# A change to a kernel

A Trainium2 kernel in raw Bass. Each change is traced through the code before it is run; then its result is given, and at the end why.

## The inputs

From the reference program:

~~~python
kernel_name = 'mk_vit_tower_cls_d2_tok_img1024_r4_02f7ba'
~~~

The reference program's inputs, by name, type and shape:

~~~text
x: float32 [64, 64, 64, 3]
cls_tok: float32 [1, 1, 256]
L0_tok_W: float32 [768, 256]
L0_attn_W_qkv: float32 [768, 256]
L0_attn_b_qkv: float32 [768]
L0_attn_W_out: float32 [256, 256]
L0_attn_b_out: float32 [256]
L0_ffn_in_proj_w: float32 [768, 256]
L0_ffn_in_proj_b: float32 [768]
L0_ffn_out_proj_w: float32 [256, 256]
L0_ffn_out_proj_b: float32 [256]
L0_ffn_gate_w: float32 [8, 256]
L0_ffn_gate_b: float32 [8]
L0_ffn_expert_w: float32 [8, 256, 256]
L0_ffn_expert_b: float32 [8, 256]
L0_ffn_ln1_w: float32 [256]
L0_ffn_ln1_b: float32 [256]
L0_ffn_ln2_w: float32 [256]
L0_ffn_ln2_b: float32 [256]
L1_attn_w_gate: float32 [256, 4]
L1_attn_w_q: float32 [256, 128]
L1_attn_w_k: float32 [4, 256, 128]
L1_attn_w_v: float32 [4, 256, 256]
L1_attn_w_gk1: float32 [4, 256, 16]
L1_attn_w_gk2: float32 [4, 16, 128]
L1_attn_b_gk: float32 [4, 128]
L1_attn_w_ks: float32 [256, 128]
L1_attn_w_vs: float32 [256, 256]
L1_attn_w_gk1s: float32 [256, 16]
L1_attn_w_gk2s: float32 [16, 128]
L1_attn_b_gks: float32 [128]
L1_attn_w_g: float32 [256, 256]
L1_attn_w_o: float32 [256, 256]
L1_attn_norm_w: float32 [64]
L1_ffn_Wr: float32 [256, 8]
L1_ffn_Wg: float32 [8, 256, 512]
L1_ffn_Wu: float32 [8, 256, 512]
L1_ffn_Wd: float32 [8, 512, 256]
L1_ffn_Sg: float32 [256, 512]
L1_ffn_Su: float32 [256, 512]
L1_ffn_Sd: float32 [512, 256]
~~~

## The kernel

This version passes the check below. Parts that the changes do not touch are left out, as marked.

~~~python
from contextlib import ExitStack
import concourse.bass as bass
from concourse import mybir
F32 = mybir.dt.float32
BF16 = mybir.dt.bfloat16
U32 = mybir.dt.uint32
ALU = mybir.AluOpType
ACT = mybir.ActivationFunctionType
AX = mybir.AxisListType
B, PATCHES, S = 64, 16, 17
E = 256
KC = E // 128
FEAT = 768
FC = FEAT // 128
SEQS = 7
TOK = SEQS * S
GROUPS = -(-B // SEQS)
PAIRS = GROUPS // 2
LAST_TOK = (B - (GROUPS - 1) * SEQS) * S
H0, D0 = 16, 16
NE0 = 8
H1, DK, DV = 4, 32, 64
MEM, CAP, LOW = 4, 9, 16
SLOT = 64
PAIRM = MEM // 2
NE1, FF = 8, 512
EPS = 1e-5
FAR = -1e30
GATE_NORM = 16.0
QSCALE1 = float(DK) ** -0.5
DM = MEM * CAP * SLOT
DALL = DM + S * TOK
M_PARTS = [range(3 * p, 3 * p + 3) for p in range(CAP // 3)]
S_PARTS = [range(0, 9), range(9, S)]
MP, SP = len(M_PARTS), len(S_PARTS)
FILL_V, FILL_A = 96, 96
TILES = (2 * B * S + NE1 * 127) // 128
FULL = -(-B * S // 128)
EW = 2 * KC * FF + (FF // 128) * E
PACKS = {
    "tok": [("w_tok", FC * E), ("cls", E), ("is_cls", TOK)],
    "l0": [("wqk0", KC * 2 * E), ("wv0", KC * E), ("wo0", KC * E), ("bqk0", 4), ("bv0", E), ("bo0", E),
           ("headmask", 8),
           ("wqk1", KC * 2 * E), ("wv1", KC * E), ("wo1", KC * E), ("bqk1", 4), ("bv1", E), ("bo1", E),
           ("rope_cos", E), ("rope_sin", 128)],
    "l0f": [("w_gate0", KC * NE0), ("b_gate0", NE0), ("w_exp0", KC * NE0 * E), ("b_exp0", E),
            ("ln1_w", E), ("ln1_b", E), ("ln2_w", E), ("ln2_b", E)],
    "l1": [("w_gate1", KC * MEM), ("w_g", KC * E), ("wq", KC * 128), ("wks", KC * 128), ("wvs", KC * E),
           ("wgk1s", KC * LOW), ("wgk2s", 128), ("wk", KC * MEM * 128), ("wv", KC * MEM * E),
           ("wgk1", KC * MEM * LOW), ("wgk2", MEM * 128), ("bgk", MEM + 1), ("w_o", KC * E),
           ("norm_w", E), ("upto", TOK), ("same", TOK), ("seq9", 1), ("iota64", SLOT), ("keep", MEM * SLOT + TOK),
           ("hsel", FILL_A), ("bmask9", SEQS), ("bmask17", SEQS),
# ... lines 53 to 56 left out
WIDTH = {k: sum(w for _, w in v) for k, v in PACKS.items()}
SLOTS = 1 + NE1
ARENA = {"l0": WIDTH["l0"], "l0f": WIDTH["l0f"], "tok": WIDTH["tok"], "patches": 2 * FC * TOK, "area0": DALL,
         "l1": WIDTH["l1"]}
EARLY = sum(w for k, w in ARENA.items() if k != "l1") // EW
SHARED = B * S // 128 + (B * S % 128 > 0)
FIRST = 5
UNROLL = 4
assert TILES % UNROLL == 0
def view(ap, off, *dims):
    return bass.AP(ap.tensor, ap.offset + off, [list(ap.ap[0])] + [list(d) for d in dims])
FRONT_AT = (-1, 6.4, 17, 31.3, 41.2, 51.2, 56.2, 66.2, 79.7)
class Steps:
    def __init__(self, eng, sem):
        self.eng, self.sem, self.n = eng, sem, 0
    def mark(self, ins):
        ins.then_inc(self.sem, 1)
        self.n += 1
    def wait(self):
        self.eng.wait_ge(self.sem, self.n)
    def end(self):
        self.wait()
        self.eng.sem_clear(self.sem)
def weave(*halves):
    due = [[next(h, None), n, h] for n, h in enumerate(halves)]
    due = [d for d in due if d[0] is not None]
    while due:
        due.sort(key=lambda d: d[:2])
        at = next(due[0][2], None)
        if at is None:
            due.pop(0)
        else:
            due[0][0] = at
def in_turn(*parts):
    for p in parts:
        yield from p
def placed(half):
    for at in half:
        n = min(max(int(at // 10), 0), len(FRONT_AT) - 2)
        yield FRONT_AT[n] + (at - 10 * n) * (FRONT_AT[n + 1] - FRONT_AT[n]) / 10
def all_groups(eng, begin, front, back):
    weave(in_turn(begin(0, 0)))
    weave(placed(front(0, 0)), in_turn(begin(1, 0)))
    with eng.Fori(0, PAIRS - 1) as i:
        weave(in_turn(back(0, i), begin(0, i + 1)), placed(front(1, i)))
        weave(in_turn(back(1, i), begin(1, i + 1)), placed(front(0, i + 1)))
    weave(back(0, PAIRS - 1), placed(front(1, PAIRS - 1)))
    weave(back(1, PAIRS - 1))
def tower_kernel(nc, xp_d, packs_d, masks_d, experts_d, x_d, xs_d, y_d, ysh_d, out_d):
    with ExitStack() as ctx, ExitStack() as phase1:
        def keep(name, shape, dt=F32):
            return ctx.enter_context(nc.sbuf_tensor(name, shape, dt))
        def sb(name, shape, dt=F32):
            return phase1.enter_context(nc.sbuf_tensor(name, shape, dt))
        def sem(name):
            return ctx.enter_context(nc.semaphore(name))
        PS = [ctx.enter_context(nc.psum_tensor(f"ps{u}", [128, 4, 512], F32)) for u in (0, 1)]
# ... lines 114 to 122 left out
        C = {}
# ... lines 124 to 128 left out
        masks = sb("masks", [128, 2 * TOK + 128], BF16)
        identb = masks[:, 2 * TOK:]
# ... lines 131 to 133 left out
        def two(name, shape, dt=F32):
            return [sb(f"{name}{u}", shape, dt) for u in (0, 1)]
# ... lines 136 to 158 left out
        c0, c1, cw = two("c0", [128, 8]), two("c1", [128, 8]), two("cw", [128, 8])
        p12, rp = two("p12", [128, 1]), two("rp", [128, 1])
        rt, w2, t9, s1, vd, code = (two(n, [128, 4]) for n in ("rt", "w2", "t9", "s1", "vd", "code"))
        ms, mse, rs4 = (two(n, [128, 4]) for n in ("ms", "mse", "rs4"))
        U = [pack["area0"], sb("area", [128, DALL])]
        SC = H0 * TOK
        dA = [U[u][:, 0:SC] for u in (0, 1)]
        kPT = [U[u][:, SC:2 * SC] for u in (0, 1)]
        qT = [U[u][:, 2 * SC:2 * SC + 2 * TOK] for u in (0, 1)]
        kT = [U[u][:, 2 * SC + 2 * TOK:2 * SC + 4 * TOK] for u in (0, 1)]
        o = [U[u][:, 2 * SC:2 * SC + E] for u in (0, 1)]
        rr = [U[u][:, SC:SC + E] for u in (0, 1)]
        rq = [U[u][:, SC + E:SC + 2 * E] for u in (0, 1)]
        acc = [U[u][:, 0:E] for u in (0, 1)]
        NZ = MEM * SLOT + TOK
        xg = [U[u][:, 0:512] for u in (0, 1)]
        z1M = [U[u][:, 512:768] for u in (0, 1)]
        z1S = [U[u][:, 768:768 + TOK] for u in (0, 1)]
        OH = [U[u][:, 1024:1280] for u in (0, 1)]
# ... lines 178 to 188 left out
        landed = {k: sem(f"landed_{k}") for k in [*PACKS, "masks"]}
# ... lines 190 to 194 left out
        own_f = {e: sem(f"{e}_front_step") for e in ("dve", "pool")}
        own_b = {e: sem(f"{e}_back_step") for e in ("dve", "pool", "act")}
        stats, rstd_ready, norm = (
            {"a": sem(f"{n}_begin"), "f": sem(f"{n}_front"), "b": sem(f"{n}_back")} for n in (
                "stats", "rstd_ready", "norm"))
        turned, turn_copied = ({"a": sem(f"{n}_begin"), "f": sem(f"{n}_front"), "b": sem(f"{n}_back")} for n in (
            "turned", "turn_copied"))
        projected, gate, logits, softmaxed = ({"f": sem(f"{n}_front"), "b": sem(f"{n}_back")} for n in (
            "projected", "gate", "logits", "softmaxed"))
        qkv, qk_copied, km_pool, km_dve, v_copied = ([sem(f"{n}_{k}") for k in (0, 1)] for n in (
            "qkv", "qk_copied", "km_pool", "km_dve", "v_copied"))
        (scores, maxed, exped, p_turned, pt_act, pt_dve, av, attended,
         res_ready, roped, experts, exp_read, c_ready, c_turned, c_copied, bias_ready) = (sem(n) for n in (
            "scores", "maxed", "exped", "p_turned", "pt_act",
            "pt_dve", "av", "attended", "res_ready", "roped", "experts", "exp_read", "c_ready", "c_turned",
            "c_copied", "bias_ready"))
        (g_prod, sh_prod, vs_prod, sh_copied, routed, counted, onehot, weighted, gathered, xg_copied, oh_turned,
         oh_copied, z1_prod, z1_copied, qm_prod, qm_copied, vm_prod, z2_prod, zabs, lned, sig_in, sig_out,
         summed_up, exponents, sh_exponents, dexped_m, mem_prod, sh_pairs, a_prod, a_spread, om_prod, om_copied, o_prod, gated,
         rms_ms, rms_ready, gs_ready, gs_scaled, g_copied) = (sem(n) for n in (
# ... lines 215 to 219 left out
        def tokens(u, i):
            return LAST_TOK if isinstance(i, int) and (u, i) == (1, PAIRS - 1) else TOK
        def nth(i, k, per_half, u):
            return i * (2 * per_half) + (u * per_half + k + 1)
        LNF, LNB, TF, TC, TB = 2, 2, 5, 5, 3
        ROOTS = 4
        UU = (0, 1)
# ... lines 227 to 229 left out
        def _(sp):
            sp.dma_start(pack["route"][:], packs_d["route"]).then_inc(landed["route"], 16)
            sp.dma_start(pack["tok"], packs_d["tok"]).then_inc(landed["tok"], 16)
            for u in UU:
                sp.dma_start(xp[u], xp_d[u]).then_inc(x_landed[u], 16)
            sp.dma_start(masks[:], masks_d).then_inc(landed["masks"], 16)
            for k in ("l0", "l0f", "l1"):
                sp.dma_start(pack[k], packs_d[k]).then_inc(landed[k], 16)
            sp.wait_ge(pool_ready, 1)
            for j in range(TILES):
                sp.dma_start(xs_d[j * 128:(j + 1) * 128, :], zeros[:]).then_inc(cleared, 16)
            def store_inputs(i, u):
                sp.wait_ge(norm["b"], nth(i, 1, LNB, u))
                sp.dma_start(x_d[bass.ds((2 * i + u) * TOK, TOK), :], xn[u][:TOK, :]).then_inc(x_stored[u], 16)
# ... lines 244 to 258 left out
        def _(pe):
            mm, tp = nc.tensor.matmul, nc.tensor.transpose
            pe.wait_ge(landed["route"], 16)
            pe.wait_ge(landed["tok"], 16)
            def turn(u, tk, half, blocks, bank=3):
                for c, s in enumerate(blocks):
                    last = tp(PS[u][:, bank, c * TOK:c * TOK + tk], s, C["turner"][:tk, :tk])
                last.then_inc(turned[half], 1)
            def chunks(x, tk, n=KC):
                return [x[:tk, c * 128:(c + 1) * 128] for c in range(n)]
            def rows_product(u, tk, bank, w, n, lo=0):
                for c in range(KC):
                    last = mm(PS[u][:tk, bank, lo:lo + n], xT[u][:, c * TOK:c * TOK + tk],
                              w[:, c * n:(c + 1) * n], start=(c == 0), stop=(c == KC - 1))
                return last
            def v_product(u, tk, k):
                rows_product(u, tk, 2, C[f"wv{k}"], E).then_inc(qkv[k], 1)
            def qk_products(u, tk, k):
                for j in (2, 3, 0, 1):
                    for c in range(KC):
                        w = C[f"wqk{k}"][:, c * 2 * E + j * 128:c * 2 * E + (j + 1) * 128]
                        last = mm(PS[u][:, j // 2, (j % 2) * TOK:(j % 2) * TOK + tk], w,
                                  xT[u][:, (2 * k + c) * TOK:(2 * k + c) * TOK + tk], start=(c == 0), stop=(c == KC - 1))
                    if j % 2:
                        last.then_inc(qkv[k], 1)
            def begin(u, i):
                yield 62
                pe.wait_ge(x_landed[u], i * 16 + 16)
                mm(PS[u][:TOK, 2, 0:E], C["is_cls"][0:1, :], C["cls"][0:1, :], start=True, stop=False)
                for c in range(FC):
                    last = mm(PS[u][:TOK, 2, 0:E], xp[u][:, c * TOK:(c + 1) * TOK], C["w_tok"][:, c * E:(c + 1) * E],
                              start=False, stop=(c == FC - 1))
                last.then_inc(tok_used[u], 1)
                yield 71
                pe.wait_ge(norm["a"], nth(i, 0, 1, u))
                turn(u, TOK, "a", chunks(xn[u], TOK))
                yield 69.5
                pe.wait_ge(turn_copied["a"], nth(i, 0, 1, u))
                yield 69.5
                pe.wait_ge(landed["l0"], 16)
                qk_products(u, TOK, 0)
                yield 72
                v_product(u, TOK, 0)
            def front(u, i):
                tk = tokens(u, i)
                for k in (0, 1):
# ... lines 305 to 309 left out
                        yield 26
                        pe.wait_ge(roped, nth(i, 0, 1, u))
                        turn(u, tk, "f", chunks(rr[u], tk), bank=0)
                        yield 25
                        pe.wait_ge(turn_copied["f"], nth(i, 1, TC, u))
                        v_product(u, tk, 1)
                        yield 28.5
                        pe.wait_ge(turn_copied["f"], nth(i, 2, TC, u))
                        qk_products(u, tk, 1)
                    for hf in (0, 1):
                        for b in (2 * hf, 2 * hf + 1):
                            yield 7 + z + b
                            if b == 0:
                                pe.wait_ge(landed["masks"], 16)
                                pe.wait_ge(qk_copied[k], nth(i, 2, 3, u))
                                pe.wait_ge(km_dve[k], nth(i, 0, 1, u))
                            if b == 2:
                                pe.wait_ge(km_pool[k], nth(i, 0, 1, u))
                                pe.wait_ge(v_copied[k], nth(i, 0, 1, u))
                            mm(view(PS[u][:tk, b, :], 0, [TOK, 4], [1, tk]), identb[:tk, :tk],
                               view(masks[:tk], k * TOK, [0, 4], [1, tk]), start=True, stop=False)
                            mm(view(PS[u][:tk, b, :], 0, [TOK, 4], [1, tk]), qT[u][:, (b // 2) * TOK:(b // 2) * TOK + tk],
                               view(kPT[u], b * 4 * TOK, [TOK, 4], [1, tk]), start=False, stop=True).then_inc(scores, 1)
                    for hf in (0, 1):
                        yield 14 + z + 2.5 * hf
                        for hd in range(8 * hf, 8 * hf + 8):
                            if hd % 4 == 0:
                                pe.wait_ge(exped, nth(i, 4 * k + hd // 4, 8, u))
                            last = tp(PS[u][:tk, hd // 4, (hd % 4) * TOK:(hd % 4) * TOK + tk],
                                      dA[u][:tk, hd * TOK:hd * TOK + tk], C["turner"][:tk, :tk])
                        last.then_inc(p_turned, 1)
                    W = D0 + 1
# ... lines 342 to 360 left out
                yield 59.5
                pe.wait_ge(landed["l0f"], 16)
                pe.wait_ge(turn_copied["f"], nth(i, 4, TC, u))
                rows_product(u, tk, 0, C["w_gate0"], NE0).then_inc(gate["f"], 1)
                for j in range(4):
# ... lines 366 to 373 left out
                    if j == 2:
# ... lines 375 to 378 left out
                        pe.wait_ge(c_copied, nth(i, 0, 1, u))
                        mm(PS[u][:tk, 0, 256:512], cT[u][:NE0, :tk], C["b_exp0"][:NE0, :], start=True, stop=True).then_inc(bias_ready, 1)
            def back(u, i):
                tk = tokens(u, i)
# ... lines 383 to 385 left out
                yield 2.5
                pe.wait_ge(landed["l1"], 16)
                pe.wait_ge(turn_copied["b"], nth(i, 0, TB, u))
                x0 = [xT[u][:, c * TOK:(c + 1) * TOK] for c in range(KC)]
# ... lines 390 to 400 left out
                mm(PS[u][:tk, 0, 8:8 + MEM], C["upto"][:tk, :tk], rt[u][:tk, :], start=True, stop=True)
                mm(PS[u][:tk, 0, 12:12 + MEM], C["same"][:tk, :tk], rt[u][:tk, :], start=True, stop=True).then_inc(counted, 1)
                yield 9
                pe.wait_ge(onehot, nth(i, 0, 1, u))
# ... lines 405 to 432 left out
                for m in range(MEM):
                    mm(PS[u][:, 3, m * SLOT:(m + 1) * SLOT], C["wgk2"][:LOW, m * 128:(m + 1) * 128], z1M[u][:LOW, m * SLOT:(m + 1) * SLOT], start=True, stop=True)
                mm(PS[u][:, 3, 256:256 + TOK], C["wgk2s"][:LOW, :], z1S[u][:LOW, :], start=True, stop=True).then_inc(z2_prod, 1)
                yield 12
                for m in range(MEM):
# ... lines 438 to 495 left out
        def _(act):
            A = nc.scalar.activation
            nc.scalar.preload_act_table_set("natural_log_exp_and_others")
            act.wait_ge(landed["l0"], 16)
            def copy_turn(u, half, value, bank=3, to=0):
                act.wait_ge(turned[half], value)
                return A(xT[u][:, to * TOK:(to + 2) * TOK], PS[u][:, bank, 0:2 * TOK], ACT.Copy)
            def softmax_exp(u, tk, half, value, n, dst):
                act.wait_ge(logits[half], value)
                A(dst[u][:tk, 0:n], d8[u][:tk, 0:n], ACT.Exp, accum_out=ssum[u][:tk, :]).then_inc(softmaxed[half], 1)
            def copy_qk(u, tk, i, k, at):
                for half in (0, 1):
                    yield at + 1.5 * half
                    act.wait_ge(qkv[k], nth(i, k + half, 3, u))
                    for n in (0, 1):
                        last = A((kT, qT)[half][u][:, n * TOK:n * TOK + tk], PS[u][:, 1 - half, n * TOK:n * TOK + tk],
                                 ACT.Identity, bias=C[f"bqk{k}"][:, 2 * (1 - half) + n:2 * (1 - half) + n + 1])
                        if half == 0 or n == 1:
                            last.then_inc(qk_copied[k], 1)
            def begin(u, i):
                yield 69
                copy_turn(u, "a", nth(i, 0, 1, u)).then_inc(turn_copied["a"], 1)
                yield from copy_qk(u, TOK, i, 0, 71.5)
            def front(u, i):
                tk = tokens(u, i)
                for k in (0, 1):
                    z = 35 * k - 7
                    if k == 1:
                        yield 25
                        copy_turn(u, "f", nth(i, 1, TF, u)).then_inc(turn_copied["f"], 1)
                        yield 26.5
                        copy_turn(u, "f", nth(i, 2, TF, u), bank=0, to=2).then_inc(turn_copied["f"], 1)
                        yield from copy_qk(u, tk, i, 1, 35.5)
                    for b in range(4):
                        yield 10.5 + z + 1.1 * b
                        act.wait_ge(maxed, nth(i, 4 * k + b, 8, u))
                        for hd in range(4 * b, 4 * b + 4):
                            last = A(dA[u][:tk, hd * TOK:hd * TOK + tk], PS[u][:tk, hd // 4, (hd % 4) * TOK:(hd % 4) * TOK + tk],
                                     ACT.Exp, scale=float(D0) ** -0.5, bias=mxh[u][:tk, hd:hd + 1])
                        last.then_inc(exped, 1)
                    yield 14.5 + z
                    act.wait_ge(p_turned, nth(i, 2 * k, 4, u))
                    turned_heads = [512, 2], [TOK, 4], [1, tk]
                    A(view(kPT[u][:tk], 0, [4 * TOK, 2], [TOK, 4], [1, tk]), view(PS[u][:tk, 0, :], 0, *turned_heads), ACT.Copy).then_inc(pt_act, 1)
                    yield 26 + z
                    copy_turn(u, "f", nth(i, 3 * k, TF, u)).then_inc(turn_copied["f"], 1)
                yield 59
                copy_turn(u, "f", nth(i, 4, TF, u)).then_inc(turn_copied["f"], 1)
                yield 61
                softmax_exp(u, tk, "f", nth(i, 0, 1, u), NE0, pr)
                yield 65.5
                act.wait_ge(c_turned, nth(i, 0, 1, u))
                A(cT[u][:NE0, :], PS[u][:NE0, 0, 128:128 + TOK], ACT.Copy).then_inc(c_copied, 1)
            def back(u, i):
                tk = tokens(u, i)
                own = Steps(act, own_b["act"])
                def sigmoid_parts(g, dst, at):
                    own.mark(A(dst, g, ACT.Abs))
                    own.wait()
                    own.mark(A(dst, dst, ACT.Exp, scale=-1.0))
                    own.wait()
                    A(dst, dst, ACT.Ln, bias=1.0).then_inc(sig_out, 1)
                    yield at + 2
                    act.wait_ge(sig_in, nth(i, 0, 1, u))
                    A(dst, dst, ACT.Exp).then_inc(sig_out, 1)
# ... lines 561 to 595 left out
                own.wait()
                A(az[u], az[u], ACT.Ln, bias=1.0).then_inc(lned, 1)
                yield 17.5
                act.wait_ge(vm_prod, nth(i, 0, 1, u))
# ... lines 600 to 623 left out
        def _(pool):
            G = nc.gpsimd
# ... lines 626 to 631 left out
            G.memset(zeros[:], 0.0)
            G.memset(Dp[:], FAR).then_inc(pool_ready, 1)
            for u in UU:
                pool.sem_inc(x_stored[u], 16)
            pool.sem_inc(dexped[1], SP)
            pool.wait_ge(pool_ready, 1)
            def inverse_root(u, tk, half, value):
                pool.wait_ge(stats[half], value)
                G.tensor_tensor(rstd[u][:tk, :], ve[u][:tk, :], roots[:tk, 0:1], ALU.pow).then_inc(rstd_ready[half], 1)
            def keys_by_head(u, tk, i, k, at):
                yield at
                pool.wait_ge(qk_copied[k], nth(i, 1, 3, u))
                G.tensor_tensor(view(kPT[u], 8 * TOK, [TOK, 8], [1, tk]), view(kT[u], TOK, [0, 8], [1, tk]),
                                view(C["headmask"], 0, [1, 8], [0, tk]), ALU.mult).then_inc(km_pool[k], 1)
            def begin(u, i):
                yield 67
                inverse_root(u, TOK, "a", nth(i, 0, 1, u))
                yield from keys_by_head(u, TOK, i, 0, 72.5)
            def front(u, i):
                tk = tokens(u, i)
                for k in (0, 1):
                    z = 35 * k - 7
                    yield (-7, 26)[k]
                    pool.wait_ge(landed["l0"], 16)
                    if k == 0:
                        pool.wait_ge(norm["a"], nth(i, 0, 1, u))
                    else:
                        pool.wait_ge(norm["f"], nth(i, 0, LNF, u))
                    G.tensor_tensor(hb[u][:tk, :], (h, xa)[k][u][:tk, :], C[f"bo{k}"][:tk, :], ALU.add).then_inc(res_ready, 1)
                    if k == 1:
                        yield from keys_by_head(u, tk, i, 1, 32)
                    yield 29.5 + z
                    inverse_root(u, tk, "f", nth(i, k, ROOTS, u))
                yield 74.5
                inverse_root(u, tk, "f", nth(i, 2, ROOTS, u))
                yield 77.5
                inverse_root(u, tk, "f", nth(i, 3, ROOTS, u))
            def back(u, i):
                tk = tokens(u, i)
                own = Steps(pool, own_b["pool"])
                seqs = tk // S
                yield 9
                pool.wait_ge(onehot, nth(i, 0, 1, u))
                G.tensor_tensor(view(OHw[u][:tk], 0, [SLOT, MEM], [1, SLOT]), view(OH[u][:tk], 0, [SLOT, MEM], [1, SLOT]),
                                view(w2[u][:tk], 0, [1, MEM], [0, SLOT]), ALU.mult).then_inc(weighted, 1)
                yield 18
                pool.wait_ge(summed_up, nth(i, 0, 1, u))
                pool.wait_ge(dexped[1 - u], (i + 1) * SP)
                for steps in S_PARTS:
                    for t in steps:
# ... lines 682 to 687 left out
                for p, steps in enumerate(S_PARTS):
                    yield (24, 28.5)[p]
                    pool.wait_ge(dexped[u], (i + u) * SP + p + 1)
                    e = view(U[u][:], DM + steps[0] * TOK, [TOK, len(steps)], [1, tk])
                    own.mark(G.tensor_tensor(e, e, view(kS[u][:], 0, [0, len(steps)], [1, tk]), ALU.mult))
# ... lines 693 to 696 left out
                yield 33
                pool.wait_ge(landed["l1"], 16)
                pool.wait_ge(gs_ready, nth(i, 0, 1, u))
                G.tensor_tensor(gs[u][:tk, :], gs[u][:tk, :], C["norm_w"][:tk, :], ALU.mult).then_inc(gs_scaled, 1)
                yield 52
                pool.wait_ge(rms_ms, nth(i, 0, 1, u))
                G.tensor_tensor(rs4[u][:tk, :], mse[u][:tk, :], roots[:tk, 0:4], ALU.pow).then_inc(rms_ready, 1)
                yield 58.2
# ... lines 705 to 708 left out
        def _(dve):
            V = nc.vector
            TT, TS, STT = V.tensor_tensor, V.tensor_scalar, V.scalar_tensor_tensor
            dve.wait_ge(pool_ready, 1)
            dve.wait_ge(landed["route"], 16)
            def statistics(own, u, tk, half, src):
                own.wait()
                own.mark(V.bn_stats(st[u][:tk, :], src[u][:tk, :]))
                own.wait()
                own.mark(V.bn_aggr(mv[u][:tk, :], st[u][:tk, :]))
                own.wait()
                TS(ve[u][:tk, :], mv[u][:tk, 1:2], EPS, None, ALU.add).then_inc(stats[half], 1)
            def normalize(u, tk, half, src, dst):
                TS(dst[u][:tk, :], src[u][:tk, :], mv[u][:tk, 0:1], rstd[u][:tk, :], ALU.subtract, ALU.mult).then_inc(norm[half], 1)
            def weighted_norm(own, u, tk, value, src, dst, w, b):
                own.wait()
                own.mark(STT(src[u][:tk, :], src[u][:tk, :], mv[u][:tk, 0:1], C[w][:tk, :], ALU.subtract, ALU.mult))
                own.wait()
                dve.wait_ge(rstd_ready["f"], value)
                return STT(dst[u][:tk, :], src[u][:tk, :], rstd[u][:tk, :], C[b][:tk, :], ALU.mult, ALU.add)
            def top_two(own, u, tk, half, value, n, p, at):
                own.wait()
                own.mark(V.tensor_reduce(mxs[u][:tk, :], lg[u][:tk, 0:n], AX.X, ALU.max))
                own.wait()
                TS(d8[u][:tk, 0:n], lg[u][:tk, 0:n], mxs[u][:tk, :], None, ALU.subtract).then_inc(logits[half], 1)
                yield at
                dve.wait_ge(softmaxed[half], value)
                own.mark(V.reciprocal(rsum[u][:tk, :], ssum[u][:tk, :]))
                own.wait()
                own.mark(TS(p[u][:tk, 0:n], p[u][:tk, 0:n], rsum[u][:tk, :], None, ALU.mult))
                own.wait()
                own.mark(V.max(mx8[u][:tk, :], p[u][:tk, :]))
                own.wait()
                own.mark(V.max_index(ix[u][:tk, :], mx8[u][:tk, :], p[u][:tk, :]))
                own.wait()
                own.mark(V.tensor_copy(ixf[u][:tk, :], ix[u][:tk, 0:2]))
                own.wait()
                if half == "f" or n == MEM:
                    STT(c0[u][:tk, 0:n], C["eight"][:tk, 0:n], ixf[u][:tk, 0:1], p[u][:tk, 0:n], ALU.is_equal, ALU.mult)
                    own.mark(STT(c1[u][:tk, 0:n], C["eight"][:tk, 0:n], ixf[u][:tk, 1:2], p[u][:tk, 0:n], ALU.is_equal, ALU.mult))
            def keys_by_head(u, tk, i, k, at):
                yield at
                dve.wait_ge(landed["l0"], 16)
                dve.wait_ge(qk_copied[k], nth(i, 0, 3, u))
                TT(view(kPT[u], 0, [TOK, 8], [1, tk]), view(kT[u], 0, [0, 8], [1, tk]),
                   view(C["headmask"], 0, [1, 8], [0, tk]), ALU.mult).then_inc(km_dve[k], 1)
            def copy_v(u, tk, i, k, at):
                yield at
                dve.wait_ge(qkv[k], nth(i, 2 - 2 * k, 3, u))
                TT(view(vS[u][:tk], 0, [D0 + 1, H0], [1, D0]), view(PS[u][:tk, 2, :], 0, [D0, H0], [1, D0]),
                   view(C[f"bv{k}"][:tk], 0, [D0, H0], [1, D0]), ALU.add).then_inc(v_copied[k], 1)
            def begin(u, i):
                own = Steps(dve, own_b["dve"])
                yield 65.5
                dve.wait_ge(tok_used[u], i + 1)
                own.mark(V.tensor_copy(h[u][:TOK, :], PS[u][:TOK, 2, 0:E]))
                statistics(own, u, TOK, "a", h)
                yield 67.5
                dve.wait_ge(rstd_ready["a"], nth(i, 0, 1, u))
                dve.wait_ge(x_stored[u], i * 16 + 16)
                normalize(u, TOK, "a", h, xn)
                own.end()
                yield from keys_by_head(u, TOK, i, 0, 72.5)
                yield from copy_v(u, TOK, i, 0, 73.5)
            def front(u, i):
                tk = tokens(u, i)
                own = Steps(dve, own_f["dve"])
                mark, wait = own.mark, own.wait
                for k in (0, 1):
                    z = 35 * k - 7
                    if k == 1:
                        yield from copy_v(u, tk, i, 1, 29)
                        yield from keys_by_head(u, tk, i, 1, 32.5)
                    for b in range(4):
                        yield 8.5 + z + 1.1 * b
                        dve.wait_ge(scores, nth(i, 4 * k + b, 8, u))
                        m = mxh[u][:tk, 4 * b:4 * b + 4]
                        mark(V.tensor_reduce(m, view(PS[u][:tk, b, :], 0, [TOK, 4], [1, tk]), AX.X, ALU.max))
                        wait()
                        TS(m, m, -float(D0) ** -0.5, None, ALU.mult).then_inc(maxed, 1)
                    yield 16.5 + z
                    dve.wait_ge(p_turned, nth(i, 2 * k + 1, 4, u))
# ... lines 791 to 796 left out
                    TT(view(o[u][:tk], 0, [D0, H0], [1, D0]), view(PS[u][:tk, 0, :], 0, [D0 + 1, H0], [1, D0]),
                       view(rden[u][:tk], 0, [1, H0], [0, D0]), ALU.mult).then_inc(attended, 1)
                    yield 28 + z
                    dve.wait_ge(projected["f"], nth(i, k, 2, u))
# ... lines 801 to 815 left out
                    else:
                        yield 58
                        dve.wait_ge(landed["l0f"], 16)
                        weighted_norm(own, u, tk, nth(i, 1, ROOTS, u), xn, xa, "ln1_w", "ln1_b").then_inc(norm["f"], 1)
                yield 59.5
# ... lines 821 to 853 left out
            def back(u, i):
# ... lines 855 to 858 left out
                def sigmoid(g, e, at):
                    yield at
                    dve.wait_ge(sig_out, nth(i, 0, 2, u))
                    STT(e, g, 0.0, e, ALU.min, ALU.subtract).then_inc(sig_in, 1)
                    yield at + 1.5
                    dve.wait_ge(sig_out, nth(i, 1, 2, u))
# ... lines 865 to 872 left out
                wait()
                STT(rt[u][:tk, :], C["eight"][:tk, 0:MEM], ixf[u][:tk, 1:2], t9[u][:tk, :], ALU.is_equal, ALU.add).then_inc(routed, 1)
                mark(TT(p12[u][:tk, :], mx8[u][:tk, 0:1], mx8[u][:tk, 1:2], ALU.add))
                wait()
# ... lines 877 to 880 left out
                yield 6.5
                dve.wait_ge(landed["l1"], 16)
                dve.wait_ge(counted, nth(i, 0, 1, u))
                mark(TS(t9[u][:tk, :], PS[u][:tk, 0, 12:16], -float(CAP), 0.0, ALU.add, ALU.max))
# ... lines 885 to 900 left out
                wait()
                STT(az[u], zz[u], -1.0, zz[u], ALU.mult, ALU.max).then_inc(zabs, 1)
                yield 17.5
                dve.wait_ge(lned, nth(i, 0, 1, u))
# ... lines 905 to 975 left out
def expert_phase(nc, ctx, PS, C, arena, w_landed, shared_landed, h_all, picked, out_stored, experts_d, x_d, xs_d, y_d, ysh_d, out_d):
    def sb(name, shape, dt=F32):
        return ctx.enter_context(nc.sbuf_tensor(name, shape, dt))
    def sem(name):
        return ctx.enter_context(nc.semaphore(name))
    GE = GROUPS * NE1
    rows = sb("token_rows", [128, 2 * GROUPS * E])
    oh = [sb(f"oh{k}", [128, GE]) for k in (0, 1)]
    both, tot, cum, incl, pos = (sb(n, [128, GE]) for n in ("both", "tot", "cum", "incl", "pos"))
# ... lines 985 to 1000 left out
    UU = (0, 1)
    ALL = SHARED + TILES
    LAST = FIRST + TILES
    EARLY_G = FIRST * 128 // TOK
    def stored(t):
        return (t // 2 + 2) * 16
    def loop_half(q, i):
        return i * (UNROLL // 2) + (FIRST + q) // 2
    def rows_of(g):
        return min(TOK, B * S - g * TOK)
# ... lines 1011 to 1013 left out
        def load(t, u, src):
            sp.wait_ge(r_turned, t - 1)
            sp.dma_start(xs[u][:], src).then_inc(row_landed[u], 16)
        def store(t, u, dst):
            sp.wait_ge(y_copied, t + 1)
            sp.dma_start(dst, y[u][:]).then_inc(y_stored[u], 16)
        def shared_rows(t):
            k = t if t < FIRST else t - TILES
            return slice(k * 128, (k + 1) * 128)
# ... lines 1023 to 1060 left out
    def _(pe):
        mm, tp = nc.tensor.matmul, nc.tensor.transpose
        pe.wait_ge(rout, 1)
        mm(PS[1][:TOK, 3, 0:GE], C["tri"][:TOK, :], both[:TOK, :], start=True, stop=True)
        mm(PS[1][:TOK, 3, GE:2 * GE], C["ones"][:TOK, :], both[:TOK, :], start=True, stop=True).then_inc(counts, 1)
        def turn_rows(u, landed):
            pe.wait_ge(row_landed[u], landed)
            tp(PS[u][:, 0, 0:128], xs[u][:, 0:128], C["turner"])
            tp(PS[u][:, 0, 128:256], xs[u][:, 128:256], C["turner"]).then_inc(r_turned, 1)
        def up(p, u, n, e_at):
            pe.wait_ge(r_copied, n)
            for c in range(KC):
                last = mm(PS[u][:, 1 + p, :], xsT[u][:, c * 128:(c + 1) * 128],
                          view(arena[:], e_at + (p * KC + c) * FF, [1, FF]), start=(c == 0), stop=(c == KC - 1))
            last.then_inc((gated, upped)[p], 1)
        def turn_inner(u, n):
            pe.wait_ge(inner, n)
            for c in range(4):
                last = tp(PS[u][:, 3, c * 128:(c + 1) * 128], hm[u][:, c * 128:(c + 1) * 128], C["turner"])
            last.then_inc(i_turned, 1)
        def down(u, n, e_at, rows_read=None):
            pe.wait_ge(i_copied, n)
            if rows_read is not None:
                pe.wait_ge(r_copied, rows_read)
            for c in range(4):
                last = mm(PS[u][:, 0, 256:512], hmT[u][:, c * 128:(c + 1) * 128],
                          view(arena[:], e_at + 2 * KC * FF + c * E, [1, E]), start=(c == 0), stop=(c == 3))
            last.then_inc(downed, 1)
        def expert_of(j):
            return pe.value_load(teu[0:1, bass.ds(j, 1)], min_val=0, max_val=NE1 * EW)
        def step(t, half, u, e_this, e_next, more):
            if e_next is not None:
                up(0, 1 - u, t + 2, e_next)
# ... lines 1094 to 1124 left out
    def _(act):
        A = nc.scalar.activation
        def abs_part(u, n):
            act.wait_ge(gated, n)
            A(eg[u][:], PS[u][:, 1, :], ACT.Abs).then_inc(astep, 1)
        def log_part(u, n):
            act.wait_ge(astep, 2 * n - 1)
            A(eg[u][:], eg[u][:], ACT.Exp, scale=-1.0).then_inc(astep, 1)
            act.wait_ge(astep, 2 * n)
            A(eg[u][:], eg[u][:], ACT.Ln, bias=1.0).then_inc(logged, 1)
        def sigmoid(u, n):
            act.wait_ge(lowered, n)
            A(eg[u][:], eg[u][:], ACT.Exp).then_inc(sigmoided, 1)
        def copy_inner(u, n):
            act.wait_ge(i_turned, n)
            A(hmT[u][:], PS[u][:, 3, :], ACT.Copy).then_inc(i_copied, 1)
        def copy_y(u, n, stored):
            act.wait_ge(downed, n)
            act.wait_ge(y_stored[u], stored)
            A(y[u][:], PS[u][:, 0, 256:512], ACT.Copy).then_inc(y_copied, 1)
        def step(t, half, u, more=True):
            if more:
                abs_part(1 - u, t + 2)
            copy_inner(u, t + 1)
            if more:
                log_part(1 - u, t + 2)
                sigmoid(1 - u, t + 2)
            copy_y(u, t + 1, half * 16 + 16)
        for g in range(GROUPS):
            act.dma_start(rows[:rows_of(g), g * E:(g + 1) * E], x_d[g * TOK:g * TOK + rows_of(g), :]).then_inc(x_back, 16)
        for e in range(EARLY, SLOTS):
            act.dma_start(arena[:, e * EW:(e + 1) * EW], experts_d[:, e * EW:(e + 1) * EW]).then_inc(w_landed, 16)
# ... lines 1157 to 1167 left out
    def _(pool):
        G = nc.gpsimd
        for u in UU:
            pool.sem_inc(y_stored[u], 16)
        pool.wait_ge(placed, 1)
        pool.wait_ge(x_back, GROUPS * 16)
        for k in (0, 1):
            for g in range(GROUPS):
                n = rows_of(g)
                G.indirect_dma_start(xs_d, bass.IndirectOffsetOnAxis(posu[:n, k * GROUPS + g:k * GROUPS + g + 1], 0),
                                     rows[:n, g * E:(g + 1) * E], None).then_inc(scattered, 16)
        for u in UU:
            pool.wait_ge(y_stored[u], stored(LAST - 1 - (LAST - 1 - u) % 2))
        for g in range(GROUPS):
            n = rows_of(g)
# ... lines 1183 to 1187 left out
    def _(dve):
        V = nc.vector
        TT, TS, STT = V.tensor_tensor, V.tensor_scalar, V.scalar_tensor_tensor
        n_steps = [0]
        def link(ins):
            ins.then_inc(dstep, 1)
            n_steps[0] += 1
            dve.wait_ge(dstep, n_steps[0])
        T = slice(0, TOK)
# ... lines 1197 to 1206 left out
        def copy_rows(u, n):
            dve.wait_ge(r_turned, n)
            V.tensor_copy(xsT[u][:], PS[u][:, 0, 0:256]).then_inc(r_copied, 1)
# ... lines 1210 to 1235 left out
        def lower(u, n):
            dve.wait_ge(logged, n)
            STT(eg[u][:], PS[u][:, 1, :], 0.0, eg[u][:], ALU.min, ALU.subtract).then_inc(lowered, 1)
        def products(u, n):
            dve.wait_ge(sigmoided, n)
            TT(eg[u][:], eg[u][:], PS[u][:, 1, :], ALU.mult).then_inc(dstep, 1)
            dve.wait_ge(upped, n)
            dve.wait_ge(dstep, n + own)
            TT(hm[u][:], eg[u][:], PS[u][:, 2, :], ALU.mult).then_inc(inner, 1)
        def step(t, u, rows_next, more=True):
            if rows_next:
                copy_rows(u, t + 3)
            if more:
                lower(1 - u, t + 2)
                products(1 - u, t + 2)
# ... lines 1251 to 1258 left out
        def weigh(g):
            n = rows_of(g)
            dve.wait_ge(fetched[g], 32)
            add = lambda k: STT(h_all[:n, g, :], rows[:n, (2 * g + k) * E:(2 * g + k + 1) * E], wgt[k][:n, g:g + 1], h_all[:n, g, :], ALU.mult, ALU.add)
            link(add(0))
            return add(1)
# ... lines 1265 to 1279 left out
def _pack_arrays(inp, np):
    f = np.float32
    def rows(w):
        k, n = w.shape
        return w.reshape(k // 128, 128, n).transpose(1, 0, 2).reshape(128, -1)
    def row(v, n=128):
        return np.broadcast_to(v.reshape(1, -1), (n, v.size))
    def col(v):
        return v.reshape(-1, 128).T
    tok = np.arange(TOK)
    seq, pos = tok // S, tok % S
    a = {}
    a["w_tok"] = rows(inp["L0_tok_W"])
    a["cls"] = inp["cls_tok"].reshape(1, E)
    a["is_cls"] = (pos == 0).astype(f)[None]
    w = inp["L0_attn_W_qkv"].reshape(H0, 3, D0, E)
    bq = inp["L0_attn_b_qkv"].reshape(H0, 3, D0)
    q, k, v = (w[:, j].reshape(E, E).T for j in range(3))
    a["wqk0"], a["wv0"] = rows(np.concatenate([q, k], 1)), rows(v)
    a["bqk0"] = np.concatenate([col(bq[:, 0].reshape(-1)), col(bq[:, 1].reshape(-1))], 1)
    a["bv0"] = row(bq[:, 2].reshape(-1))
    a["wo0"], a["bo0"] = rows(inp["L0_attn_W_out"].T), row(inp["L0_attn_b_out"])
    a["headmask"] = (np.arange(128)[:, None] // D0 == np.arange(8)[None]).astype(f)
    w, bb = inp["L0_ffn_in_proj_w"], inp["L0_ffn_in_proj_b"]
    a["wqk1"], a["wv1"] = rows(w[:2 * E].T), rows(w[2 * E:].T)
    a["bqk1"], a["bv1"] = col(bb[:2 * E]), row(bb[2 * E:])
    a["wo1"], a["bo1"] = rows(inp["L0_ffn_out_proj_w"].T), row(inp["L0_ffn_out_proj_b"])
    inv = (1.0 / 10000.0 ** (np.arange(0, D0, 2, dtype=f) / f(D0))).astype(f)
    ang = pos.astype(f)[:, None] * inv[None]
    a["rope_cos"] = np.tile(np.repeat(np.cos(ang), 2, axis=1), (1, H0))
    a["rope_sin"] = np.tile(np.sin(ang), (1, H0))
    a["w_gate0"], a["b_gate0"] = rows(inp["L0_ffn_gate_w"].T), row(inp["L0_ffn_gate_b"])
    a["w_exp0"] = rows(inp["L0_ffn_expert_w"].transpose(2, 0, 1).reshape(E, NE0 * E))
    a["b_exp0"] = inp["L0_ffn_expert_b"]
    for n in ("ln1_w", "ln1_b", "ln2_w", "ln2_b"):
# ... lines 1315 to 1323 left out
    a["w_o"], a["norm_w"] = rows(inp["L1_attn_w_o"]), row(np.tile(inp["L1_attn_norm_w"], H1))
    same = seq[:, None] == seq[None]
# ... lines 1326 to 1330 left out
    a["keep"] = row(np.concatenate([np.tile((slot % CAP != 0) & (slot < SEQS * CAP), MEM), pos != 0]).astype(f))
# ... lines 1332 to 1340 left out
    a["step_g"] = row(np.tile(np.arange(GROUPS) != 0, NE1).astype(f))
# ... lines 1342 to 1347 left out
        at = 0
# ... lines 1349 to 1354 left out
def kernel(**inputs):
# ... lines 1356 to 1366 left out
    same = tok[:, None] // S == tok[None] // S
    masks = np.zeros((128, 2 * TOK + 128), np.float32)
# ... lines 1369 to 1371 left out
    masks = masks.astype(ml_dtypes.bfloat16)
# ... lines 1373 to 1380 left out
    aps = {k: nc.dram_tensor(k, a.shape, mybir.dt.from_np(a.dtype), kind="ExternalInput").ap() for k, a in arrays.items()}
    out = nc.dram_tensor("out_0_dram", (B * S, E), F32, kind="ExternalOutput").ap()
    x_d = nc.dram_tensor("expert_in", (GROUPS * TOK, E), F32, kind="Internal").ap()
    xs_d = nc.dram_tensor("expert_rows", (TILES * 128, E), F32, kind="Internal").ap()
    ysh_d = nc.dram_tensor("shared_out", (SHARED * 128, E), F32, kind="Internal").ap()
    y_d = nc.dram_tensor("expert_out", (TILES * 128, E), F32, kind="Internal").ap()
# ... lines 1387 to 1390 left out
~~~

## The check

Each version is built for the chip and then run in the instruction-level simulator with its race detector on. The run must end, and the outputs must be finite and agree with the reference within bounds. A version can fail by a data race, a semaphore race, a deadlock, NaN or inf, wrong values, a read of memory that it has not written, or a refusal by the build. The simulator fills memory that was never written with NaN and refuses most reads of bytes that still belong to an earlier tile.

## Change 1, to the kernel above

~~~diff
--- before.py
+++ after.py
@@ -40,7 +40,7 @@
 PACKS = {
     "tok": [("w_tok", FC * E), ("cls", E), ("is_cls", TOK)],
     "l0": [("wqk0", KC * 2 * E), ("wv0", KC * E), ("wo0", KC * E), ("bqk0", 4), ("bv0", E), ("bo0", E),
-           ("headmask", 8),
+           ("headmask", 2),
            ("wqk1", KC * 2 * E), ("wv1", KC * E), ("wo1", KC * E), ("bqk1", 4), ("bv1", E), ("bo1", E),
            ("rope_cos", E), ("rope_sin", 128)],
     "l0f": [("w_gate0", KC * NE0), ("b_gate0", NE0), ("w_exp0", KC * NE0 * E), ("b_exp0", E),
@@ -165,7 +165,6 @@
         dA = [U[u][:, 0:SC] for u in (0, 1)]
         kPT = [U[u][:, SC:2 * SC] for u in (0, 1)]
         qT = [U[u][:, 2 * SC:2 * SC + 2 * TOK] for u in (0, 1)]
-        kT = [U[u][:, 2 * SC + 2 * TOK:2 * SC + 4 * TOK] for u in (0, 1)]
         o = [U[u][:, 2 * SC:2 * SC + E] for u in (0, 1)]
         rr = [U[u][:, SC:SC + E] for u in (0, 1)]
         rq = [U[u][:, SC + E:SC + 2 * E] for u in (0, 1)]
@@ -201,8 +200,8 @@
             "turned", "turn_copied"))
         projected, gate, logits, softmaxed = ({"f": sem(f"{n}_front"), "b": sem(f"{n}_back")} for n in (
             "projected", "gate", "logits", "softmaxed"))
-        qkv, qk_copied, km_pool, km_dve, v_copied = ([sem(f"{n}_{k}") for k in (0, 1)] for n in (
-            "qkv", "qk_copied", "km_pool", "km_dve", "v_copied"))
+        qkv, q_copied, k_split, v_copied = ([sem(f"{n}_{k}") for k in (0, 1)] for n in (
+            "qkv", "q_copied", "k_split", "v_copied"))
         (scores, maxed, exped, p_turned, pt_act, pt_dve, av, attended,
          res_ready, roped, experts, exp_read, c_ready, c_turned, c_copied, bias_ready) = (sem(n) for n in (
             "scores", "maxed", "exped", "p_turned", "pt_act",
@@ -316,20 +315,24 @@
                         yield 28.5
                         pe.wait_ge(turn_copied["f"], nth(i, 2, TC, u))
                         qk_products(u, tk, 1)
-                    for hf in (0, 1):
-                        for b in (2 * hf, 2 * hf + 1):
-                            yield 7 + z + b
-                            if b == 0:
-                                pe.wait_ge(landed["masks"], 16)
-                                pe.wait_ge(qk_copied[k], nth(i, 2, 3, u))
-                                pe.wait_ge(km_dve[k], nth(i, 0, 1, u))
-                            if b == 2:
-                                pe.wait_ge(km_pool[k], nth(i, 0, 1, u))
-                                pe.wait_ge(v_copied[k], nth(i, 0, 1, u))
-                            mm(view(PS[u][:tk, b, :], 0, [TOK, 4], [1, tk]), identb[:tk, :tk],
-                               view(masks[:tk], k * TOK, [0, 4], [1, tk]), start=True, stop=False)
-                            mm(view(PS[u][:tk, b, :], 0, [TOK, 4], [1, tk]), qT[u][:, (b // 2) * TOK:(b // 2) * TOK + tk],
-                               view(kPT[u], b * 4 * TOK, [TOK, 4], [1, tk]), start=False, stop=True).then_inc(scores, 1)
+                    yield 7 + z
+                    pe.wait_ge(landed["masks"], 16)
+                    pe.wait_ge(q_copied[k], nth(i, 0, 1, u))
+                    pe.wait_ge(k_split[k], nth(i, 0, 1, u))
+                    for b in range(4):
+                        if b == 2:
+                            yield 8.5 + z
+                            pe.wait_ge(v_copied[k], nth(i, 0, 1, u))
+                        mm(view(PS[u][:tk, b, :], 0, [TOK, 4], [1, tk]), identb[:tk, :tk],
+                           view(masks[:tk], k * TOK, [0, 4], [1, tk]), start=True, stop=False)
+                    for c in range(KC):
+                        for b in range(4):
+                            strip = slice(32 * b, 32 * b + 32)
+                            last = mm(view(PS[u][:tk, b, :], 2 * c * TOK, [TOK, 2], [1, tk]),
+                                      qT[u][strip, c * TOK:c * TOK + tk],
+                                      view(kPT[u][strip], 2 * c * TOK, [TOK, 2], [1, tk]), start=False, stop=(c == KC - 1))
+                            if c == KC - 1:
+                                last.then_inc(scores, 1)
                     for hf in (0, 1):
                         yield 14 + z + 2.5 * hf
                         for hd in range(8 * hf, 8 * hf + 8):
@@ -503,19 +506,17 @@
             def softmax_exp(u, tk, half, value, n, dst):
                 act.wait_ge(logits[half], value)
                 A(dst[u][:tk, 0:n], d8[u][:tk, 0:n], ACT.Exp, accum_out=ssum[u][:tk, :]).then_inc(softmaxed[half], 1)
-            def copy_qk(u, tk, i, k, at):
-                for half in (0, 1):
-                    yield at + 1.5 * half
-                    act.wait_ge(qkv[k], nth(i, k + half, 3, u))
-                    for n in (0, 1):
-                        last = A((kT, qT)[half][u][:, n * TOK:n * TOK + tk], PS[u][:, 1 - half, n * TOK:n * TOK + tk],
-                                 ACT.Identity, bias=C[f"bqk{k}"][:, 2 * (1 - half) + n:2 * (1 - half) + n + 1])
-                        if half == 0 or n == 1:
-                            last.then_inc(qk_copied[k], 1)
+            def copy_q(u, tk, i, k, at):
+                yield at
+                act.wait_ge(qkv[k], nth(i, k + 1, 3, u))
+                for n in (0, 1):
+                    last = A(qT[u][:, n * TOK:n * TOK + tk], PS[u][:, 0, n * TOK:n * TOK + tk],
+                             ACT.Identity, bias=C[f"bqk{k}"][:, n:n + 1])
+                last.then_inc(q_copied[k], 1)
             def begin(u, i):
                 yield 69
                 copy_turn(u, "a", nth(i, 0, 1, u)).then_inc(turn_copied["a"], 1)
-                yield from copy_qk(u, TOK, i, 0, 71.5)
+                yield from copy_q(u, TOK, i, 0, 73)
             def front(u, i):
                 tk = tokens(u, i)
                 for k in (0, 1):
@@ -525,7 +526,7 @@
                         copy_turn(u, "f", nth(i, 1, TF, u)).then_inc(turn_copied["f"], 1)
                         yield 26.5
                         copy_turn(u, "f", nth(i, 2, TF, u), bank=0, to=2).then_inc(turn_copied["f"], 1)
-                        yield from copy_qk(u, tk, i, 1, 35.5)
+                        yield from copy_q(u, tk, i, 1, 37)
                     for b in range(4):
                         yield 10.5 + z + 1.1 * b
                         act.wait_ge(maxed, nth(i, 4 * k + b, 8, u))
@@ -638,15 +639,9 @@
             def inverse_root(u, tk, half, value):
                 pool.wait_ge(stats[half], value)
                 G.tensor_tensor(rstd[u][:tk, :], ve[u][:tk, :], roots[:tk, 0:1], ALU.pow).then_inc(rstd_ready[half], 1)
-            def keys_by_head(u, tk, i, k, at):
-                yield at
-                pool.wait_ge(qk_copied[k], nth(i, 1, 3, u))
-                G.tensor_tensor(view(kPT[u], 8 * TOK, [TOK, 8], [1, tk]), view(kT[u], TOK, [0, 8], [1, tk]),
-                                view(C["headmask"], 0, [1, 8], [0, tk]), ALU.mult).then_inc(km_pool[k], 1)
             def begin(u, i):
                 yield 67
                 inverse_root(u, TOK, "a", nth(i, 0, 1, u))
-                yield from keys_by_head(u, TOK, i, 0, 72.5)
             def front(u, i):
                 tk = tokens(u, i)
                 for k in (0, 1):
@@ -658,8 +653,6 @@
                     else:
                         pool.wait_ge(norm["f"], nth(i, 0, LNF, u))
                     G.tensor_tensor(hb[u][:tk, :], (h, xa)[k][u][:tk, :], C[f"bo{k}"][:tk, :], ALU.add).then_inc(res_ready, 1)
-                    if k == 1:
-                        yield from keys_by_head(u, tk, i, 1, 32)
                     yield 29.5 + z
                     inverse_root(u, tk, "f", nth(i, k, ROOTS, u))
                 yield 74.5
@@ -746,12 +739,14 @@
                 if half == "f" or n == MEM:
                     STT(c0[u][:tk, 0:n], C["eight"][:tk, 0:n], ixf[u][:tk, 0:1], p[u][:tk, 0:n], ALU.is_equal, ALU.mult)
                     own.mark(STT(c1[u][:tk, 0:n], C["eight"][:tk, 0:n], ixf[u][:tk, 1:2], p[u][:tk, 0:n], ALU.is_equal, ALU.mult))
-            def keys_by_head(u, tk, i, k, at):
+            def split_keys(u, tk, i, k, at):
                 yield at
                 dve.wait_ge(landed["l0"], 16)
-                dve.wait_ge(qk_copied[k], nth(i, 0, 3, u))
-                TT(view(kPT[u], 0, [TOK, 8], [1, tk]), view(kT[u], 0, [0, 8], [1, tk]),
-                   view(C["headmask"], 0, [1, 8], [0, tk]), ALU.mult).then_inc(km_dve[k], 1)
+                dve.wait_ge(qkv[k], nth(i, k, 3, u))
+                for c in range(KC):
+                    last = STT(view(kPT[u], 2 * c * TOK, [TOK, 2], [1, tk]), view(PS[u][:, 1, :], c * TOK, [0, 2], [1, tk]),
+                               C[f"bqk{k}"][:, 2 + c:3 + c], view(C["headmask"], 0, [1, 2], [0, tk]), ALU.add, ALU.mult)
+                last.then_inc(k_split[k], 1)
             def copy_v(u, tk, i, k, at):
                 yield at
                 dve.wait_ge(qkv[k], nth(i, 2 - 2 * k, 3, u))
@@ -768,7 +763,7 @@
                 dve.wait_ge(x_stored[u], i * 16 + 16)
                 normalize(u, TOK, "a", h, xn)
                 own.end()
-                yield from keys_by_head(u, TOK, i, 0, 72.5)
+                yield from split_keys(u, TOK, i, 0, 72.5)
                 yield from copy_v(u, TOK, i, 0, 73.5)
             def front(u, i):
                 tk = tokens(u, i)
@@ -778,7 +773,7 @@
                     z = 35 * k - 7
                     if k == 1:
                         yield from copy_v(u, tk, i, 1, 29)
-                        yield from keys_by_head(u, tk, i, 1, 32.5)
+                        yield from split_keys(u, tk, i, 1, 32.5)
                     for b in range(4):
                         yield 8.5 + z + 1.1 * b
                         dve.wait_ge(scores, nth(i, 4 * k + b, 8, u))
@@ -1295,14 +1290,17 @@
     w = inp["L0_attn_W_qkv"].reshape(H0, 3, D0, E)
     bq = inp["L0_attn_b_qkv"].reshape(H0, 3, D0)
     q, k, v = (w[:, j].reshape(E, E).T for j in range(3))
-    a["wqk0"], a["wv0"] = rows(np.concatenate([q, k], 1)), rows(v)
-    a["bqk0"] = np.concatenate([col(bq[:, 0].reshape(-1)), col(bq[:, 1].reshape(-1))], 1)
+    strips = np.arange(H0).reshape(4, 2, 2).transpose(1, 0, 2).reshape(-1)
+    by_strip = (strips[:, None] * D0 + np.arange(D0)).reshape(-1)
+    a["wqk0"], a["wv0"] = rows(np.concatenate([q[:, by_strip], k[:, by_strip]], 1)), rows(v)
+    a["bqk0"] = np.concatenate([col(bq[:, j].reshape(-1)[by_strip]) for j in (0, 1)], 1)
     a["bv0"] = row(bq[:, 2].reshape(-1))
     a["wo0"], a["bo0"] = rows(inp["L0_attn_W_out"].T), row(inp["L0_attn_b_out"])
-    a["headmask"] = (np.arange(128)[:, None] // D0 == np.arange(8)[None]).astype(f)
+    a["headmask"] = (np.arange(128)[:, None] // D0 % 2 == np.arange(2)[None]).astype(f)
     w, bb = inp["L0_ffn_in_proj_w"], inp["L0_ffn_in_proj_b"]
-    a["wqk1"], a["wv1"] = rows(w[:2 * E].T), rows(w[2 * E:].T)
-    a["bqk1"], a["bv1"] = col(bb[:2 * E]), row(bb[2 * E:])
+    both_strips = np.concatenate([by_strip, E + by_strip])
+    a["wqk1"], a["wv1"] = rows(w[both_strips].T), rows(w[2 * E:].T)
+    a["bqk1"], a["bv1"] = col(bb[both_strips]), row(bb[2 * E:])
     a["wo1"], a["bo1"] = rows(inp["L0_ffn_out_proj_w"].T), row(inp["L0_ffn_out_proj_b"])
     inv = (1.0 / 10000.0 ** (np.arange(0, D0, 2, dtype=f) / f(D0))).astype(f)
     ang = pos.astype(f)[:, None] * inv[None]
~~~

### Trace

1. The diff, in order:
 - `headmask` goes from 8 columns to 2, so pack `l0` shrinks by 6 floats.
 - The `kT` view is dropped.
 - Semaphores `qk_copied`, `km_pool`, `km_dve` give way to `q_copied`, `k_split`.
 - PE scores: four mask matmuls come first, then eight K=32 matmuls, strip b into bank b.
 - ACT `copy_qk` becomes `copy_q` (bank 0 to `qT`).
 - Pool loses `keys_by_head` and its calls.
 - DVE `split_keys` reads PSUM bank 1 and writes slots 0..3 of `kPT`.
 - Host: q/k columns and biases are permuted by `by_strip`, and the mask is by parity.

2. Arena size. Before: tok 6*256+256+119 = 1911; l0 2*2564+8+256+128 = 5520; l0f 16+8+4096+256+1024 = 5400; patches 1428; area0 2304+2023 = 4327. The sum is 18586. `EW` is 2048+1024 = 3072, so `EARLY` = 6 (18432). After the change the sum is 18580, still 6. The margin is 148 floats, so the slot count stays put.

3. Does the host permutation match the banks? `arange(16).reshape(4,2,2)[b][c][e]` is 4b+2c+e; after the transpose, position c*8+2b+e holds head 4b+2c+e. Chunk 0 therefore has heads 0,1,4,5,8,9,12,13, and chunk 1 has 2,3,6,7,10,11,14,15. For b=1, c=1, partitions 32..47 of chunk 1 are head 6 and 48..63 head 7. The output goes to bank 1, columns 2*119 and 3*119, and the softmax reads head hd at bank hd//4, slot hd%4: heads 6 and 7. For b=3, c=1 the heads are 14 and 15, in slots 2 and 3. All agree.

4. Mask parity: partition//16 % 2 equals e. Inside a strip, e=0 keeps the lower 16 rows and e=1 the upper 16. The zeroed rows remove the other head in the K=32 contraction. `view(C["headmask"], 0, [1, 2], [0, tk])` stays inside the 2 columns.

5. Biases. `bqk0` is q chunks 0,1 then k chunks 0,1. `split_keys` takes columns 2+c and `copy_q` column n. `bb[both_strips]` gives the same order for layer 1, and `w[both_strips]` covers q rows then k rows. V stays in head order, and slot 4b+j carries that head through `dA`, so V meets the right probabilities.

6. `qkv` indices. At k=0 PE posts keys, queries, v: indices 0,1,2. At k=1 it posts v, keys, queries. `split_keys` waits `nth(i, k, 3, u)`: index 0, then 1, keys both times. `copy_q` waits k+1: index 1, then 2, queries. Values at k=1, u=0: i=0 waits 2 and 3; i=2 waits 14 and 15; i=4 waits 26 and 27. Each counts the intended increment.

7. New semaphores. `q_copied[k]` and `k_split[k]` get one increment per half, and PE waits i*2+u+1. At i=0 that is 1, then 2; at i=4 it is 9, then 10. ACT and DVE each serve halves in that order, so no increment is missing and none is doubled.

8. Operands of the STT: in0 is PSUM bank 1 with a step-0 repeat, the scalar is [128,1] in SBUF, in1 is SBUF, the output SBUF fp32. That is one PSUM tensor input, within what the Trainium skill (PSUM) allows for VectorE.

9. Removed waits: could DVE overwrite `kPT` too early, since it no longer waits for ACT's key copy? The write covers U floats 1904..2379. At k=1 earlier users include `rr` (turned by PE), `rq` (written and read by DVE) and transposed P (written by ACT, read by PE). ACT's two `copy_turn` calls raise `turn_copied["f"]`, on which `qk_products` waits, and PE's reads precede them. `qkv` therefore carries both ACT and PE history to DVE. At begin, `turn_copied["a"]` does the same after ACT's earlier back work. Pool's slots 8..15 are no longer written, and its `rstd_ready["a"]` precedes DVE's normalize. The old ordering survives by this other path.

10. Banks. PE overwrites bank 0 after `q_copied`, bank 1 after `k_split`, and bank 2 after `v_copied`, which still sits before b=2. Bank 3's last turn was copied before qk products. Hence no DVE or ACT read meets a mask matmul. `qT` has no new overlap; `o` is written only after the transposes that follow its readers.

11. Accumulation. Each mask matmul with start=True writes all 4*tk columns of its bank and sets bits. Strip c=0 adds on slots 0,1 and c=1 on slots 2,3, neither with start. Slots 0,1 never see stop=True, but `last_mm` has no observable effect on the chip. Both parts are complete when `scores` rises: the increment is on c=1, and matmuls complete in program order.

12. Row tiles. The skill warns that different row tiles must not write one bank at once. Strip b always writes bank b, so the four concurrent strips use four banks. The mask matmul is the question. At tk=119 it spans all row groups, and strips cannot run beside it. At tk = LAST_TOK = 17 it needs only rows 0..31, while strip 3 (rows 96..127) later writes bank 3, the same bank as the fourth mask, with no semaphore between. Strip 0 sits between them on the mask's own row group and must follow the mask's stream; matmuls start and end in order, so strip 3 starts no earlier than strip 0. Simultaneous writes look unlikely, though a strict bank checker could still object. This stays a residual risk.

13. K=32 operands start at 0, 32, 64, 96 in both lhsT and rhs, the legal row positions. N is 2*119 = 238, inside one bank.

14. Deadlock. The `copy_q` marks (73, 37) are the times of the old query copy, `split_keys` keeps 72.5 and 32.5, and PE's first wait stays at 7+z. `v_copied` is awaited at 8.5+z, against a DVE copy at mark 29 in k=1. The weave gains no backward wait. Uses of removed names in omitted lines of `front`, `back` and `_pack_arrays` cannot be seen.

15. Weighing: indices, layout and orderings all close. The riskiest new access is strip b's accumulation onto the mask in bank b, above all at tk=17; it is closed by the strip/bank pairing with strip 0 in between. The forecast is a pass, with a bank conflict as the main alternative.

Verdict before the run: it passes the check (chance of passing: 71 in 100).

### Result

The version failed with a data race.

~~~text
PsumBankConflict: PSUM bank conflict (core 0): PE WRITE(ps1) and the earlier PE WRITE(ps1) both use PSUM bank 5, partitions 0-31, and nothing orders them: the earlier instruction is PE instruction #2172 and engine PE is only synchronized with PE instructions through #2170. PSUM collision: two Tensor Engine matmuls from different row tiles (stationary operands at SBUF partitions 0 and 32, tiling mode 32x32) write the same PSUM bank quadrant (partitions 0-16 and 0-16) without ordering. The PE array runs different row tiles of one tiling mode concurrently; on trn2 this is NRT error 1004 (PSUM_COLLISION) at 4 or more fp32 columns per matmul and silently wrong sums at 1-2 columns.
Prior Instruction I-1109 :  PE Matmult out=[dt.float32@ps1_set+512:[[2048, 17], [119, 4], [1, 17]]] in=[dt.bfloat16@masks_set:[[366, 17], [0, 4], [1, 17]], dt.bfloat16@masks_set+238:[[366, 17], [1, 17]]] start_tensor_calc=True stop_tensor_calc=False tile_size=(32, 32) tile_position=(0, 0) 
Current Instruction I-1117 :  PE Matmult out=[dt.float32@ps1_set+512:[[2048, 17], [119, 2], [1, 17]]] in=[dt.float32@area_set+140368:[[4327, 32], [119, 2], [1, 17]], dt.float32@area_set+142272:[[4327, 32], [1, 17]]] start_tensor_calc=False stop_tensor_calc=False tile_size=(32, 32) tile_position=(32, 0) 
~~~

## Trying a fix

Step 12 found it: at tk = 17 the mask product is 32x32 tile (0, 0) writing `ps1` bank 1 (the message's bank 5). Strip b = 1, tile (32, 0), follows unordered. The mask product must span all row groups, as at tk = 119.

~~~diff
--- before.py
+++ after.py
@@ -324,6 +324,6 @@
                             yield 8.5 + z
                             pe.wait_ge(v_copied[k], nth(i, 0, 1, u))
-                        mm(view(PS[u][:tk, b, :], 0, [TOK, 4], [1, tk]), identb[:tk, :tk],
-                           view(masks[:tk], k * TOK, [0, 4], [1, tk]), start=True, stop=False)
+                        mm(view(PS[u][:tk, b, :], 0, [TOK, 4], [1, tk]), identb[:TOK, :tk],
+                           view(masks[:TOK], k * TOK, [0, 4], [1, tk]), start=True, stop=False)
                     for c in range(KC):
                         for b in range(4):
~~~

With 119 contraction rows the mask product is no longer a row tile of the strips' tiling mode, the pairing that full groups already ran without a report. Rows 17 to 118 meet zeros of the identity, and the mask values there are finite, since full groups use them. No count or space changes. The remaining risks are the checker's treatment of a 128-row, 32-column tile and a hidden later fault in k = 1 or `back`. Chance of passing: 87 in 100.

The patched version passed the check.

The pass confirms that a 119-row mask contraction, keeping the strips, ends the report; no chip ran it. It cures the shared tiling mode without an added wait. It gives up the 17-row contraction in the last group. The cause's "must span all row groups" is too strong: an ordering wait between masks and strips is another place to mend. That rows 17 to 118 add zero rests partly on left-out lines of `masks`, backed by the full groups and the pass.

## Why change 1 failed

The Trainium skill (PSUM) leaves it to software to order writes by different row tiles into one bank. Before the change, the score matmuls contracted over all 128 partitions, so even a 17-row mask met no second row tile of its own mode. The chip has the hazard, but two full-height transposes of `back`, the masks for b = 2 and 3 and strip 0, all on row tile 0, lie between the reported pair.

The trace in hindsight. Step 12 reached the right kind of pairing but played it down to a residual risk: "strip 3 starts no earlier than strip 0. Simultaneous writes look unlikely". It took start and end order for an ordering of writes between row tiles. The Trainium skill (TensorE) has tiles starting about 4 ns apart and overlapping. Likely timing is no order. It also looked at strip 3 and missed that strip 1 against the second mask is the first different-tile pair met, since strip 0 shares the mask's row tile.

Three printed facts were enough: `identb[:tk, :tk]` with `LAST_TOK` = 17, `slice(32 * b, 32 * b + 32)`, and no wait on PE's own progress between the mask loop and the strips. The patched version alters the first of them.

Step 15 then called the risk "closed by the strip/bank pairing with strip 0 in between". The pairing separates strips from each other only, not strips from masks, and strip 0 orders nothing across row tiles. The counts in steps 2, 6, 7 and 9 recompute correctly.

To carry over. When a full-height matmul is split into row strips that accumulate onto another matmul's bank, work out the row tile and tiling mode of every writer of that bank at every shape the kernel issues, the smallest included. Two different row tiles of one tiling mode that write the same bank and quadrant need a real wait or an explicit drain between them, or a tile shape that takes them out of that pairing; issue order does not serve.
